# A change to a kernel

A Trainium2 kernel in Tile. Each change is traced through the code before it is run; then its result is given, and at the end why.

## The inputs

From the reference program:

~~~python
kernel_name = 'mk_conv_preact_d4_conv_nchw48_58f7f6'
~~~

The reference program's inputs, by name, type and shape:

~~~text
x: float32 [1, 48, 128, 128]
L0_conv_qkv_w: float32 [144, 48]
L0_conv_dw_w: float32 [144, 1, 3, 3]
L0_conv_proj_w: float32 [48, 48]
L0_conv_temperature: float32 [1, 1, 1]
L1_conv_down_w: float32 [48, 48, 5]
L1_conv_down_b: float32 [48]
L1_conv_right_w: float32 [48, 48, 5]
L1_conv_right_b: float32 [48]
L1_conv_left_w: float32 [48, 48, 5]
L1_conv_left_b: float32 [48]
L2_conv_w_hidden: float32 [288, 48, 1, 1]
L2_conv_b_hidden: float32 [288]
L2_conv_w_dw: float32 [288, 1, 3, 3]
L2_conv_b_dw: float32 [288]
L2_conv_gamma: float32 [96]
L2_conv_beta: float32 [96]
L2_conv_w_out: float32 [48, 96, 1, 1]
L2_conv_b_out: float32 [48]
L3_conv_A_log: float32 [192, 192]
L3_conv_D_param: float32 [192]
L3_conv_W_B: float32 [192, 192]
L3_conv_b_B: float32 [192]
L3_conv_W_C: float32 [192, 192]
L3_conv_b_C: float32 [192]
L3_conv_W_dt: float32 [192, 192]
L3_conv_b_dt: float32 [192]
~~~

## The kernel

This version passes the check below. Parts that the changes do not touch are left out, as marked.

~~~python
from contextlib import ExitStack
import numpy as np
import concourse.bass as bass
import concourse.tile as tile
from concourse import mybir
from concourse._compat import with_exitstack
F32 = mybir.dt.float32
F16 = mybir.dt.float16
AF = mybir.ActivationFunctionType
ALU = mybir.AluOpType
AX = mybir.AxisListType
PSUM = bass.MemoryType.PSUM
C = 48
H = W = 128
N = H * W
CH = 512
GAP = 49
SIGMOID_1 = 0.7310585786300049
class InOrder:
    def __init__(self, tc, engine):
        self.tc, self.engine, self.last = tc, engine, None
    def __getattr__(self, name):
        method = getattr(self.engine, name)
        def issue(*args, **kwargs):
            ins = method(*args, **kwargs).ins
            if self.last is not None:
                self.tc.add_manual_dep(
                    ins,
                    self.last.name,
# ... lines 30 to 34 left out
            self.last = ins
        return issue
def group_stats(nc, pool, psum, const, name="gn_ps"):
# ... lines 38 to 41 left out
    nc.tensor.matmul(pm, lhsT=gmat, rhs=mv[:, 0:1], start=True, stop=True)
    mean = pool.tile([C, 1], F32, name="gn_mean")
    nc.vector.tensor_copy(mean, pm)
    dev = pool.tile([C, 1], F32, name="gn_dev")
    nc.vector.tensor_sub(dev, mv[:, 0:1], mean)
    var = pool.tile([C, 1], F32, name="gn_var")
    nc.vector.scalar_tensor_tensor(var, dev, dev, mv[:, 1:2], ALU.mult, ALU.add)
    pv = psum.tile([C, 1], F32, name=name)
    nc.tensor.matmul(pv, lhsT=gmat, rhs=var, start=True, stop=True)
    std = pool.tile([C, 1], F32, name="gn_std")
    nc.vector.tensor_scalar_add(std, pv, 1e-5)
    nc.scalar.activation(std, std, AF.Sqrt)
    rstd = pool.tile([C, 1], F32, name="gn_rstd")
    nc.vector.reciprocal(rstd, std)
    return mean, rstd
def normalise(nc, out, in_, stats):
    mean, rstd = stats
# ... lines 59 to 75 stand in the diff
    wt = pool.tile([128, 4, cols], F32, name=name)
    nc.scalar.dma_start(wt.rearrange("c t o -> c (t o)"), dw)
    nc.vector.tensor_mul(wt, wt, w1)
    return wt
@with_exitstack
def attention(ctx, tc, xq, other, x1, const, ins):
    nc = tc.nc
    ident, blk, st = const["ident"], const["blk"], const["st"]
    NQ = N // CH
    HALF = N // 2
    kv = ctx.enter_context(tc.tile_pool(name="l0_kv", bufs=1))
    k = other[:, 0:HALF]
    v = other[:, HALF:N].rearrange("p (t c) -> p t c", c=64)
    proj = kv.tile([128, 64 + C], F32, name="proj")
    nc.vector.memset(proj, 0.0)
    for b in (0, 64):
        nc.sync.dma_start(proj[b : b + GAP, 0:C], ins["l0_proj"])
        nc.vector.memset(proj[b + 32 : b + 33, 64:], 1.0)
    temp = kv.tile([128, 1], F32, name="temp")
    nc.sync.dma_start(temp, ins["l0_temp"].to_broadcast([128, 1]))
# ... lines 96 to 100 left out
    with ExitStack() as a:
        act, pe = InOrder(tc, nc.scalar), InOrder(tc, nc.tensor)
        wp = a.enter_context(tc.tile_pool(name="l0_w", bufs=1))
        sp = a.enter_context(tc.tile_pool(name="l0_a", bufs=2))
        ps = a.enter_context(tc.tile_pool(name="l0_aps", bufs=4, space=PSUM))
        ps2 = a.enter_context(tc.tile_pool(name="l0_aps2", bufs=2, space=PSUM))
        ps1 = a.enter_context(tc.tile_pool(name="l0_aps1", bufs=1, space=PSUM))
        wt = packed_weights(nc, wp, "wt", ins["l0_w"], ins["l0_dw"], 192)
        for i in range(NQ):
            nc.vector.bn_stats(st[:, i, :], xq[0:C, i * CH : (i + 1) * CH])
        stats = group_stats(nc, wp, ps2, const, name="pss")
        R = 16
        NB = H // R
        S = W + 2
        bands = [wp.tile([128, R + 2, S], F32, name=f"band{i}") for i in range(2)]
        rests = [wp.tile([128, R, S], F32, name=f"rest{i}") for i in range(2)]
        for t in bands + rests:
            nc.gpsimd.memset(t, 0.0)
        def band(b):
            t, e = bands[b % 2], rests[b % 2]
            first = b * R - 1
            lo, hi = max(first, 0), min(first + R + 2, H)
            normalise(
                nc,
                t[0:C, lo - first : hi - first, 1 : W + 1],
                rows(xq[0:C, lo * W : hi * W]),
                stats,
            )
            if b == NB - 1:
                nc.gpsimd.memset(t[0:C, hi - first : hi - first + 1, :], 0.0)
# ... lines 131 to 135 left out
            flat = t.rearrange("c h w -> c (h w)")
            long = R * S - 2
            for n in range(2):
                for dx in range(3):
                    at = 64 * n + 16 * dx
                    nc.sync.dma_start(
                        e.rearrange("c h w -> c (h w)")[at : at + 16, 0:long],
                        flat[32:C, 2 * S + dx : 2 * S + dx + long],
                    )
            return t, e
        def conv(p, pv, te, y):
            t, e = te
            for n in range(2):
                for dx in range(3):
                    pe.matmul(
                        rows(p[n]),
                        lhsT=wt[:, dx, 0:128],
                        rhs=t[:, y + 4 * n : y + 4 * n + 4, dx : dx + W],
                        start=(dx == 0),
                        stop=False,
                    )
            def rest(out, n, c):
                at = 64 * n
                pe.matmul(
                    rows(out),
                    lhsT=wt[at : at + C, 3, c],
                    rhs=e[at : at + C, y + 4 * n : y + 4 * n + 4, 0:W],
                    start=False,
                    stop=True,
                )
            for n in range(2):
                rest(p[n], n, slice(0, 128))
            half = [pv[64 * n : 64 * n + 64] for n in range(2)]
            for dx in range(3):
                for n in range(2):
                    pe.matmul(
                        rows(half[n]),
                        lhsT=wt[:, dx, 128:192],
                        rhs=t[:, y + 4 * n : y + 4 * n + 4, dx : dx + W],
                        start=(dx == 0),
                        stop=False,
                    )
            for n in range(2):
                rest(half[n], n, slice(128, 192))
        def take(t0, p, pv):
            sqs, psss, nrms = [], [], []
            for n in range(2):
                sqs.append(sp.tile([128, CH], F32, name="sq"))
                act.activation(sqs[n], p[n], AF.Square)
            vt = sp.tile([128, CH], F32, name="vt")
            act.copy(vt, pv)
            for n in range(2):
                psss.append(ps2.tile([128, CH], F32, name="pss"))
                pe.matmul(psss[n], lhsT=blk, rhs=sqs[n], start=True, stop=True)
                nrms.append(sp.tile([128, CH], F32, name="nrm"))
                act.activation(nrms[n], psss[n], AF.Sqrt)
            pt = ps1.tile([128, 4, 2, 64], F32, name="pt")
            for i in range(4):
                pe.transpose(
                    pt[:, i].rearrange("t n c -> t (n c)"), vt[:, i * 128 : (i + 1) * 128], ident
                )
            kb = 64 * (t0 // HALF)
            tk = t0 % HALF
            left = []
            for n in range(2):
                nc.vector.tensor_scalar_max(nrms[n], nrms[n], 1e-12)
                rn = sp.tile([128, CH], F32, name="rn")
                nc.vector.reciprocal(rn, nrms[n])
                q = slice(t0 + n * CH, t0 + (n + 1) * CH)
                nc.vector.scalar_tensor_tensor(
                    xq[0:64, q], p[n][0:64], sgn[0:64], rn[0:64], ALU.mult, ALU.mult
                )
                left.append(q)
                nc.vector.tensor_mul(
                    k[kb : kb + 64, tk + n * CH : tk + (n + 1) * CH], p[n][64:128], rn[64:128]
                )
            nc.vector.tensor_copy(
                v[:, t0 // 128 : t0 // 128 + 8, :].rearrange("t (n i) c -> t i n c", n=2), pt
            )
            nc.gpsimd.memset(k[kb + 32 : kb + 33, tk : tk + 2 * CH], 1.0)
            nc.gpsimd.memset(v[:, t0 // 128 : t0 // 128 + 8, 32:33], 1.0)
            return left
        cur = band(0)
        left = []
        for b in range(NB):
            nxt = band(b + 1) if b + 1 < NB else None
            for y in range(0, R, 8):
                p = [ps.tile([128, CH], F32, name="p") for _ in range(2)]
                pv = ps1.tile([128, CH], F32, name="pv")
                conv(p, pv, cur, y)
                more = take((b * R + y) * W, p, pv)
                for q in left:
                    act.copy(xq[64:128, q], xq[0:64, q])
# ... lines 229 to 235 left out
        attend(tc, xq, k, v, x1, proj, absT, ident, st, ins, shifted=False)
    with near.Else():
        attend(tc, xq, k, v, x1, proj, absT, ident, st, ins, shifted=True)
@with_exitstack
def attend(ctx, tc, xq, k, v, x1, proj, absT, ident, st, ins, shifted):
# ... lines 241 to 246 left out
    ep = ctx.enter_context(tc.tile_pool(name="l0_e", bufs=2 * TOP))
    sp = ctx.enter_context(tc.tile_pool(name="l0_b", bufs=2))
# ... lines 249 to 342 left out
    for c in range(NQ):
        cols = slice(c * CH, (c + 1) * CH)
        if shifted and c + 1 < NQ:
            shift = Shift(c + 1)
        for n, run in enumerate(runs):
            es = [scores(cols, j) for j in run]
# ... lines 349 to 364 left out
            if n == 0:
                acc = ps_1.tile([128, CH], F32, name="acc")
            behind = [(acc, j, e) for j, e in zip(run, es)]
# ... lines 368 to 371 left out
def sweeps(ctx, tc, xq, other, x1, const, ins):
    nc = tc.nc
    pool = ctx.enter_context(tc.tile_pool(name="l1", bufs=1))
    ps1 = ctx.enter_context(tc.tile_pool(name="l1_ps1", bufs=1, space=PSUM))
    ps = ctx.enter_context(tc.tile_pool(name="l1_ps", bufs=2, space=PSUM))
    K = 64 + C
    E = 3
    S = W + 2 * E
    L = W + 1
    w = pool.tile([128, 3, 3, K], F32, name="w")
    nc.sync.dma_start(w, ins["l1_w"])
    wi = pool.tile([128, 3, K], F32, name="wi")
    nc.sync.dma_start(wi, ins["l1_wi"])
# ... lines 385 to 387 left out
    nc.gpsimd.memset(mask[64:128, W : W + 1], 0.0)
    t = other[:, 0 : S * S].rearrange("c (h s) -> c h s", s=S)
    u = xq[:, 0 : W * S].rearrange("c (w s) -> c w s", s=S)
    low, high = slice(0, E - 1), slice(S - E, S)
    def borders(b, lines):
        inside = slice(E - 1, E + W)
        nc.gpsimd.memset(b[32:64, lines, inside], 1.0)
# ... lines 395 to 397 left out
        nc.gpsimd.memset(b[64:K, lines, E + W - 1 : E + W], 0.0)
    borders(t, slice(E, E + H))
# ... lines 400 to 402 left out
    RN = 8
    for r in range(0, H, RN):
        for at, x in ((0, E), (64, E - 1)):
            nc.scalar.activation(
                t[at : at + C, E + r : E + r + RN, x : x + W],
                rows(xq[0:C, r * W : (r + RN) * W]),
# ... lines 409 to 412 left out
    borders(u, slice(0, W))
# ... lines 414 to 418 left out
    for h in range(1, H):
        steps.append((0, row(h), row(h), row(h - 1)))
    for h in range(H - 2, -1, -1):
        steps.append((0, row(h), row((h - 1) % H), row(h + 1)))
    for x in range(1, W):
        steps.append((1, col(x), col(x), col(x - 1)))
    for x in range(W - 2, -1, -1):
        steps.append((2, col(x), col(x), col(x + 1)))
    down, up, right = H - 1, 2 * (H - 1), 3 * (H - 1)
    def begin(n):
        which, _, inp, _ = steps[n]
        p = ps.tile([K, L], F32, name="p")
        nc.tensor.matmul(
            p, lhsT=wi[0:K, which, :], rhs=inp[0:K, E - 1 : E + W], start=True, stop=False
        )
        return p
    def turn(h):
        for at, y in ((0, E + h), (64, E + h - 1)):
            nc.scalar.copy(u[at : at + C, :, y], t[0:C, E + h, E : E + W])
    sums = {}
    for x, width in [(x, 16) for x in range(16, W, 16)] + [(8, 8), (4, 4), (0, 4)]:
        sums[x] = rows(other[0:C, 0:N])[:, :, x : x + width]
    todo, done = [], []
    def stretch():
        xr = todo.pop(0)
        nc.vector.bn_stats(const["st"][:, len(done), :], xr)
        done.append(xr)
    p = begin(0)
    for n, (which, out, inp, state) in enumerate(steps):
# ... lines 448 to 455 left out
        nxt = begin(n + 1) if n + 1 < len(steps) and n + 1 != up else None
        nc.vector.tensor_mul(out[0:K, E - 1 : E + W], p, mask[0:K])
        if n == down:
            turn(H - 1)
        if down <= n < up:
            turn(H - 2 - (n - down))
        if n + 1 == up:
            for r in range(0, N, 2048):
                nc.sync.dma_start(other[0:C, r : r + 2048], x1[:, r : r + 2048])
            nxt = begin(up)
        x = 4 * (H - 1) - 1 - n
        if n >= right and x in sums:
            xr = sums[x]
            nc.gpsimd.tensor_add(
                xr,
                xr,
                u[0:C, x : x + xr.shape[2], E : E + H].rearrange("c w h -> c h w"),
            )
            step = CH // xr.shape[2]
            todo += [xr[:, r : r + step] for r in range(0, H, step)]
        if n % 3 == 0 and len(todo) > 4:
            stretch()
        p = nxt
    while todo:
        stretch()
@with_exitstack
def patch_conv(ctx, tc, xq, other, const, ins):
    nc = tc.nc
# ... lines 484 to 508 stand in the diff
    nc.scalar.dma_start(beta, ins["l2_beta"].to_broadcast([128, C2]))
    wout = wp.tile([C2, C], F32, name="wout")
    nc.sync.dma_start(wout, ins["l2_wout"])
    bout = wp.tile([C, 1], F32, name="bout")
    nc.sync.dma_start(bout, ins["l2_bout"])
    def over_rows(ap):
# ... lines 515 to 591 stand in the diff
        y = sp.tile([128, G, C2], F32, name="y")
        nc.vector.tensor_sub(y, po, over_channels(mu))
        sq = sp.tile([128, G, C2], F32, name="sq")
        nc.scalar.activation(sq, y, AF.Square)
        var = sp.tile([128, G], F32, name="var")
        nc.vector.tensor_reduce(var, sq, AX.X, ALU.add)
        nc.vector.tensor_scalar(var, var, 1.0 / C2, 1e-5, ALU.mult, ALU.add)
        nc.scalar.activation(var, var, AF.Sqrt)
        nc.vector.reciprocal(var, var)
        nc.vector.tensor_mul(y, y, over_channels(var))
        nc.gpsimd.tensor_mul(y, y, over_rows(gamma))
        nc.gpsimd.tensor_add(y, y, over_rows(beta))
        nc.gpsimd.tensor_mul(y, y, qkv.pop(g)[:, :, 2 * C2 :])
        ys[g] = y
    def turn(g):
        y = ys.pop(g)
        pt = ps_o.tile([C2, G, 128], F32, name="po")
        for r in range(G):
            nc.tensor.transpose(pt[:, r, :], y[:, r, :], ident)
        yts[g] = sp.tile([C2, G, 128], F32, name="yt")
        nc.scalar.copy(yts[g], pt)
    def leave(g):
        pw = ps_o.tile([C, CH], F32, name="po")
        nc.tensor.matmul(
            pw, lhsT=wout, rhs=yts.pop(g).rearrange("c r w -> c (r w)"), start=True, stop=True
        )
        xc = xq[0:C, g * CH : (g + 1) * CH]
        nc.vector.scalar_tensor_tensor(xc, pw, bout, xc, ALU.add, ALU.add)
        nc.vector.bn_stats(const["st"][:, g, :], xc)
    NG = H // G
    fill(0)
    fill(RN)
    for g in range(NG + 3):
        if g % (RN // G) == 0 and (g // (RN // G) + 2) * RN < H:
            fill((g // (RN // G) + 2) * RN)
# ... lines 627 to 632 left out
        if g >= 3:
            turn(g - 3)
# ... lines 635 to 638 left out
        if g >= 3:
            leave(g - 3)
# ... lines 641 to 650 left out
def scan(ctx, tc, x3, const, ins, out):
    nc = tc.nc
    act, pe = InOrder(tc, nc.scalar), InOrder(tc, nc.tensor)
    ident = const["ident"]
    so = const["so"]
    C2 = 2 * C
    D = 4 * C
    L = CH
    NP = 2
    LC = NP * L
    NR = 16
    T = N // 4
    NCK = T // LC
    Q = D // 2
    P = 3
    NG = Q // P
    BK = 16
    NB = L // BK // 4
    wp = ctx.enter_context(tc.tile_pool(name="l3_w", bufs=1))
    ap = ctx.enter_context(tc.tile_pool(name="l3_a", bufs=2))
    sp = ctx.enter_context(tc.tile_pool(name="l3_s", bufs=1))
    hp = ctx.enter_context(tc.tile_pool(name="l3_h", bufs=2))
    bp = ctx.enter_context(tc.tile_pool(name="l3_b", bufs=3))
    ep = ctx.enter_context(tc.tile_pool(name="l3_e", bufs=2))
    dram = ctx.enter_context(tc.tile_pool(name="l3_y", bufs=1, space=bass.MemoryType.DRAM))
    dram2 = ctx.enter_context(tc.tile_pool(name="l3_dd", bufs=2, space=bass.MemoryType.DRAM))
    ps_a = ctx.enter_context(tc.tile_pool(name="l3_pa", bufs=2, space=PSUM))
    ps_y = ctx.enter_context(tc.tile_pool(name="l3_py", bufs=2, space=PSUM))
    ps_z = ctx.enter_context(tc.tile_pool(name="l3_pz", bufs=1, space=PSUM))
    ps_p = ctx.enter_context(tc.tile_pool(name="l3_pp", bufs=1, space=PSUM))
    def load(name, shape, eng):
        t = wp.tile(shape, F32, name=name)
        eng.dma_start(t, ins[f"l3_{name}"])
# ... lines 684 to 695 left out
    plus = ident[0:C2, 0:C2]
    minus = wp.tile([C2, C2], F32, name="minus")
    nc.scalar.mul(minus, plus, -1.0)
    sig = wp.tile([128, 128], F32, name="sig")
    nc.scalar.mul(sig, ident, SIGMOID_1)
    cw = wp.tile([128, 3, LC // BK, 2 * BK], F32, name="cw")
    nc.gpsimd.memset(cw, 0.0)
    carry = wp.tile([128, Q, 3], F32, name="carry")
    yd = dram.tile([D, T], F32, name="yd")
    yu = dram.tile([D, T], F32, name="yu")
# ... lines 706 to 708 left out
    def prepare(ci):
# ... lines 710 to 712 left out
        ct = sp.tile([128, 3, LC], F32, name="ct")
        us = []
        steps = []
        def first():
# ... lines 717 to 721 left out
            for part in range(NP):
                us.append(ap.tile([C2, 2, L], F32, name="xn"))
                src = x3[:, part * NR * W : (part + 1) * NR * W].rearrange(
                    "c (i a w) -> a c i w", a=2, w=W
                )
                raw = rows(ct[0:C2, part, :])
                for i in range(2):
                    nc.sync.dma_start(raw[i * C : (i + 1) * C], src[i])
            for part, x in enumerate(us):
                xi = rows(ct[0:C2, part, :]).rearrange("c i (j b) -> c i j b", b=2)
                xo = x.rearrange("c b (i j) -> c i j b", j=64)
                if part == 0:
                    act.activation(
                        xo, xi, AF.Identity, bias=so[:, 1:2], scale=so[:, 0:1]
                    )
                else:
                    nc.vector.tensor_scalar(xo, xi, so[:, 0:1], so[:, 1:2], ALU.mult, ALU.add)
            def both(lhsT, m):
                t = ps_a.tile([128, LC], F32, name="dA")
                for part, x in enumerate(us):
                    for b in range(2):
                        pe.matmul(
                            t[0:m, part * L : (part + 1) * L],
                            lhsT=lhsT(b),
                            rhs=x[:, b, :],
                            start=(b == 0),
                            stop=(b == 1),
                        )
                return t[0:m]
# ... lines 751 to 774 left out
            for b in range(2):
                for part, x in enumerate(us):
                    cols = slice(part * L, (part + 1) * L)
# ... lines 778 to 790 left out
        def accumulator():
            return ps_p.tile([128, L], F32, name="pp")
        def part_steps(part):
            r = {}
            tmp = ct
            cols = slice(part * L, (part + 1) * L)
            at = ci * NP + part
# ... lines 798 to 844 left out
            def total(b):
                def f():
                    r["z", b] = accumulator()
                    terms = (minus, w[:, b]), (plus, e[:, b]), (plus, ln[:, b]), (plus, dd[:, b, 1])
                    for n, (m, t) in enumerate(terms):
# ... lines 850 to 853 left out
            def take(b):
                return lambda: act.copy(dd[:, b, 0, :], r["z", b][0:C2])
# ... lines 856 to 861 left out
            def store():
                for i in range(2):
                    half = slice(i * C, (i + 1) * C)
                    for b in range(2):
                        nc.sync.dma_start(rep_by[i][:, b, :, cols], dd[half, b])
                    nc.sync.dma_start(yu_by[i][:, :, at * L : (at + 1) * L], e[half])
            def take_b(k):
                return lambda: act.activation(
                    bt[:, k, cols], r["b", k], AF.Identity, bias=bb[:, k : k + 1]
# ... lines 871 to 875 left out
            return [
# ... lines 877 to 891 left out
                [take(0), total(1)],
                [take(1)],
                [with_u, b_(0)],
                [take_b(0), b_(1)],
                [store, take_b(1), b_(2)],
                [take_b(2)],
            ]
        def place_c(h, k):
            half = slice(h * 64, (h + 1) * 64)
            return lambda: act.copy(
# ... lines 902 to 910 left out
        else:
            dd0 = sp.tile([C2, 2, 2, L], F32, name="dd")
            steps += part_steps(0) + part_steps(1)
        held = {}
        def project_c(part, k):
            def f():
                held["c"] = accumulator()
                for b in range(2):
                    pe.matmul(
                        held["c"],
                        lhsT=wc[:, b, k, :],
                        rhs=us[part][:, b, :],
# ... lines 923 to 926 left out
        def take_c(part, k):
            return lambda: act.activation(
                ct[:, k, part * L : (part + 1) * L], held["c"], AF.Identity, bias=bc[:, k : k + 1]
            )
        last = []
        for part in range(NP):
            for k in range(3):
                steps.append(last + [project_c(part, k)])
                last = [take_c(part, k)]
        steps.append(last)
        return {"bt": bt, "rep": rep}, steps, placing
    def contract(h, g, ci):
        ys = ep.tile([8, P, NP * NB, BK], F32, name="ys")
# ... lines 940 to 943 left out
        def products(part):
            def f():
                y[part] = ps_y.tile([128, NB * P * BK], F32, name="y")
                for q in range(NB):
                    for k in range(3):
                        for j in range(4):
                            m = (j * NP + part) * NB + q
                            pe.matmul(
                                y[part][
# ... lines 953 to 960 left out
        def hand_on():
            act.copy(carry[:, g * P : (g + 1) * P, :].unsqueeze(3), h[:, :, :, LC - 1 : LC])
        def take(part):
            return lambda: act.copy(ev[:, part], y[part])
        def pick():
# ... lines 966 to 970 left out
                        z[0][32 * half : 32 * half + 8, t * n : (t + 1) * n],
                        lhsT=sel[:, half * HB + t, :],
                        rhs=v[:, :, half * HB + t],
                        start=True,
                        stop=True,
                    )
        def leave(half):
            return lambda: act.copy(
                ys[:, :, :, half * HB : (half + 1) * HB].rearrange("m p q t -> m q p t"),
                z[0][32 * half : 32 * half + 8].rearrange("m (t q p) -> m q p t", t=HB, p=P),
            )
        def store():
            to = yd[g * 2 * P : (g + 1) * 2 * P, ci * LC : (ci + 1) * LC]
            to = to.rearrange("(p f) (j t) -> f j p t", f=2, j=4)
            for f in range(2):
                act.dma_start(to[f], ys[4 * f : 4 * f + 4].rearrange("m p q t -> m p (q t)"))
# ... lines 987 to 996 stand in the diff
            slots.update(finish(g))
        return slots
    def windows(t):
        return t.rearrange("d l -> (d l)").rearrange("(n t e) -> n t e", t=128, e=D)
    ends = []
    def finish(g):
        px = slice(g * CH, (g + 1) * CH)
        def read_u():
            yy, xo = ends[g % 4]
            nc.sync.dma_start(xo, x3[:, px])
            nc.sync.dma_start(yy[:, 1], windows(yu)[g])
        def read_d():
            nc.sync.dma_start(ends[g % 4][0][:, 0], windows(yd)[g])
# ... lines 1010 to 1036 stand in the diff
    for ci in range(NCK):
        r = ready
        if ci:
            steps = []
        for g in range(NG):
            h = hp.tile([128, P, 3, LC], F32, name="h")
            for slot in range(3 * P):
                p, k = divmod(slot, 3)
                i = g * P + p
                if place and (g, slot) in ((0, 6), (0, 7), (0, 8), (1, 0)):
                    place.pop(0)()
                if (g, slot) == (1, 1):
                    while place:
                        place.pop(0)()
                    if ci + 1 == NCK:
                        ct = sp.tile([128, 3, LC], F32, name="ct").rearrange("c k l -> c (k l)")
                        dd = sp.tile([C2, 2, 2, L], F32, name="dd").rearrange(
                            "c b s l -> c (b s) l"
                        )
                        for n in range(4):
                            yy = ct[:, n * 2 * D : (n + 1) * 2 * D]
                            ends.append((yy.rearrange("t (s e) -> t s e", e=D), dd[0:C, n]))
                for f in late.pop(slot, []):
# ... lines 1060 to 1062 left out
                if steps and slot in (3, 8):
                    for f in steps.pop(0):
                        f()
                if k == 0:
                    dt, du = (bp.tile([128, LC], F32, name=n) for n in ("dt", "du"))
                    for n, t in ((1, du), (0, dt)):
                        for f in range(2):
                            nc.sync.dma_start(
                                t[f * 64 : (f + 1) * 64],
                                r["rep"][2 * i + f, n : n + 1].to_broadcast([64, LC]),
                            )
                    for ks in [slice(0, 3)] if ci or i else [slice(n, n + 1) for n in range(3)]:
                        nc.gpsimd.tensor_mul(
                            h[:, p, ks],
                            du.unsqueeze(1).to_broadcast([128, ks.stop - ks.start, LC]),
                            r["bt"][:, ks],
# ... lines 1079 to 1081 left out
                nc.vector.tensor_tensor_scan(
# ... lines 1083 to 1087 left out
                    ALU.add,
# ... lines 1089 to 1092 left out
        while steps:
            for f in steps.pop(0):
# ... lines 1095 to 1101 left out
def tile_kernel(ctx: ExitStack, tc: tile.TileContext, ins: dict, out: bass.AP):
    nc = tc.nc
    cp = ctx.enter_context(tc.tile_pool(name="const", bufs=1))
    dram = ctx.enter_context(tc.tile_pool(name="x3", bufs=1, space=bass.MemoryType.DRAM))
    const = constants_on_chip(tc, cp, ins)
    x1 = dram.tile([C, N], F32, name="x1")
    x3 = dram.tile([C, N], F32, name="x3")
    with ExitStack() as image:
        xp = image.enter_context(tc.tile_pool(name="image", bufs=1))
        xa = xp.tile([128, W * (W + 6)], F32, name="xa")
        xb = xp.tile([128, (H + 6) * (W + 6)], F32, name="xb")
        for i in range(0, N, 2048):
            nc.sync.dma_start(xa[0:C, i : i + 2048], ins["x"][:, i : i + 2048])
        attention(tc, xa, xb, x1, const, ins)
        sweeps(tc, xa, xb, x1, const, ins)
        patch_conv(tc, xb, xa, const, ins)
        image_out(tc, xb, x3, const)
    scan(tc, x3, const, ins, out)
def constants_on_chip(tc, cp, ins):
    nc = tc.nc
    const = {}
    shapes = (("ident", [128, 128]), ("gmat", [C, C]), ("blk", [128, 128]), ("eye2", [C, 2 * C]))
    for name, shape in shapes:
        const[name] = cp.tile(shape, F32, name=name)
        nc.scalar.dma_start(const[name], ins[f"c_{name}"])
    const["so"] = cp.tile([2 * C, 2], F32, name="so")
    const["st"] = cp.tile([C, N // CH, 6], F32, name="st")
    return const
@with_exitstack
def image_out(ctx, tc, xq, x3, const):
    nc = tc.nc
    pool = ctx.enter_context(tc.tile_pool(name="io", bufs=1))
    psum = ctx.enter_context(tc.tile_pool(name="io_ps", bufs=1, space=PSUM))
    for i in range(0, N, 2048):
        nc.sync.dma_start(x3[:, i : i + 2048], xq[0:C, i : i + 2048])
    token_stats(tc, pool, psum, const)
def constants():
    gmat = np.kron(np.eye(C // 3), np.full((3, 3), 1.0 / 3.0))
    blk = np.zeros((128, 128))
    blk[:64, :64] = blk[64:, 64:] = 1.0
# ... lines 1142 to 1158 stand in the diff
    s = np.zeros((4, 2, 16, 16, 2, 4))
    for j in range(4):
        for h in range(2):
            for r in range(16):
                s[j, h, r, r, h, j] = 1.0
    return s.reshape(128, 16, 8)
def layout(i):
    def gapped(a):
        o = np.zeros((a.shape[0], 64), a.dtype)
        o[:, 0:32] = a[:, 0:32]
        o[:, 33:49] = a[:, 32:48]
        return o
    def qkvs(a):
        q, k, v = (gapped(a[:, n * C : (n + 1) * C]) for n in range(3))
        return np.concatenate([q, k, v], 1)
    a = {k: np.asarray(v) for k, v in i.items()}
    o = {"x": a["x"].reshape(C, N)}
    def both(a, at=(0, 64)):
        o = np.zeros((128, a.shape[1]), a.dtype)
        for b in at:
            o[b : b + a.shape[0]] = a
        return o
    def packed(w, dw):
        n = w.shape[0]
        m = 64 - n
        o = np.zeros((2, 128, 4, w.shape[1]), np.float32)
        parts = (0, slice(0, n)), (n, slice(0, m)), (64, slice(0, n)), (64 + n, slice(m, 2 * m))
        for (at, by), first in zip(parts, (0, 6, 3, 6)):
            size = by.stop - by.start
            o[0, at : at + size, 0:3] = w[by, None]
            o[1, at : at + size, 0:3] = dw[None, first : first + 3]
        size = n - 2 * m
        for at in (0, 64):
            for dx in range(3):
                rest = slice(at + dx * size, at + (dx + 1) * size)
                o[0, rest, 3] = w[2 * m :]
                o[1, rest, 3] = dw[6 + dx]
        return o.reshape(2, 128, -1)
    o["l0_w"], o["l0_dw"] = packed(
        qkvs(a["L0_conv_qkv_w"].T), qkvs(a["L0_conv_dw_w"].reshape(3 * C, 9).T)
    )
    o["l0_proj"] = gapped(a["L0_conv_proj_w"]).T[:GAP]
    o["l0_temp"] = a["L0_conv_temperature"].reshape(1, 1)
    sides = ("down", "right", "left")
    K = 64 + C
    o["l1_w"] = np.zeros((128, 3, 3, K), np.float32)
    o["l1_wi"] = np.zeros((128, 3, K), np.float32)
    for n, s in enumerate(sides):
        taps = a[f"L1_conv_{s}_w"].transpose(1, 2, 0)
        for copy, by_output in ((0, slice(0, C)), (1, slice(64, K))):
            for tap in range(5):
                i, odd = divmod(tap + copy, 2)
                at = 64 if odd else 0
                o["l1_w"][at : at + C, n, i, by_output] = taps[:, tap]
            at = 64 * copy
            o["l1_wi"][at : at + C, n, by_output] = np.eye(C)
# ... lines 1215 to 1225 stand in the diff
    o["l2_bout"] = a["L2_conv_b_out"][:, None]
    D = 4 * C
    al = a["L3_conv_A_log"].reshape(D // 2, 2, 3, 64)
    o["l3_a"] = al.transpose(1, 3, 2, 0).reshape(128, 3, D // 2)
    def by_row(v):
        v = v.reshape(C, 2, 2, *v.shape[1:])
        return v.transpose(1, 0, 2, *range(3, v.ndim)).reshape(2 * C, 2, *v.shape[3:])
    def twice(v):
        v = v.reshape(*v.shape[:-1], 3, 1, 64)
        return np.concatenate([v, v], -2).reshape(*v.shape[:-3], 3, 128)
    for s in ("B", "C"):
        o[f"l3_w{s.lower()}"] = twice(by_row(a[f"L3_conv_W_{s}"].T))
        o[f"l3_b{s.lower()}"] = twice(a[f"L3_conv_b_{s}"]).T
    wdt = by_row(a["L3_conv_W_dt"].T)
    wdt = by_row(wdt.reshape(-1, D).T).reshape(2 * C, 2, 2 * C, 2)
    o["l3_wdt"] = wdt.transpose(2, 3, 1, 0)
    o["l3_bdt"] = by_row(a["L3_conv_b_dt"])
    o["l3_dp"] = by_row(a["L3_conv_D_param"])
    return {k: np.ascontiguousarray(v) for k, v in o.items()}
def kernel(**inputs):
# ... lines 1246 to 1248 left out
    arrays, ins = {}, {}
    for name, a in {**layout(inputs), **constants()}.items():
        arrays[f"in_{name}_dram"] = a
        ins[name] = nc.dram_tensor(
# ... lines 1253 to 1255 left out
    with tile.TileContext(nc) as tc:
        tile_kernel(tc, ins, out)
    r = _run(nc, [arrays], core_ids=[0])
    return r.results[0]["out_0_dram"].reshape(1, C, H, W)
~~~

## The check

Each version is built for the chip and then run in the instruction-level simulator with its race detector on. The run must end, and the outputs must be finite and agree with the reference within bounds. A version can fail by a data race, a semaphore race, a deadlock, NaN or inf, wrong values, a read of memory that it has not written, or a refusal by the build. The simulator fills memory that was never written with NaN and refuses most reads of bytes that still belong to an earlier tile. Tile gives a tile its slot at its first write; tiles of one tag take their slots in the order in which the code first writes them, while other ready work may be reordered; a deadlock over slots is found when the kernel is built.

## Change 1, to the kernel above

~~~diff
--- before.py
+++ after.py
@@ -59,17 +59,6 @@
     nc.vector.tensor_scalar(out, in_, mean, rstd, ALU.subtract, ALU.mult)
 def rows(ap, n=W):
     return ap.rearrange("c (r w) -> c r w", w=n)
-def conv_weights(nc, pool, name, w, dw, cols):
-    w1 = pool.tile([128, cols], F32, name="w1")
-    nc.scalar.dma_start(w1, w)
-    wt = pool.tile([128, 6, cols], F32, name=name)
-    n = 3 * cols
-    flat = wt.rearrange("c t o -> c (t o)")
-    nc.scalar.dma_start(flat[0:64, 0:n], dw[:, 0:n].to_broadcast([64, n]))
-    nc.scalar.dma_start(flat[64:128, 0:n], dw[:, n : 2 * n].to_broadcast([64, n]))
-    nc.scalar.dma_start(flat[:, n:], dw[:, 2 * n :].to_broadcast([128, n]))
-    nc.vector.tensor_mul(wt, wt, w1.unsqueeze(1).to_broadcast([128, 6, cols]))
-    return wt
 def packed_weights(nc, pool, name, w, dw, cols):
     w1 = pool.tile([128, 4, cols], F32, name="w1")
     nc.scalar.dma_start(w1.rearrange("c t o -> c (t o)"), w)
@@ -484,25 +473,20 @@
     ident = const["ident"]
     C2, C6 = 2 * C, 6 * C
     G = 4
-    NF = 80
     wp = ctx.enter_context(tc.tile_pool(name="l2_w", bufs=1))
     vp = ctx.enter_context(tc.tile_pool(name="l2_v", bufs=4))
     sp = ctx.enter_context(tc.tile_pool(name="l2_s", bufs=2))
     ps_c = ctx.enter_context(tc.tile_pool(name="l2_pc", bufs=4, space=PSUM))
-    ps_f = ctx.enter_context(tc.tile_pool(name="l2_pf", bufs=2, space=PSUM))
+    ps_f = ctx.enter_context(tc.tile_pool(name="l2_pf", bufs=1, space=PSUM))
     ps_o = ctx.enter_context(tc.tile_pool(name="l2_po", bufs=2, space=PSUM))
-    wt = conv_weights(nc, wp, "wt", ins["l2_w"], ins["l2_dw"], C6)
+    wt = packed_weights(nc, wp, "wt", ins["l2_w"], ins["l2_dw"], C6)
     bdw = wp.tile([128, C6], F32, name="bdw")
     nc.sync.dma_start(bdw, ins["l2_bdw"])
     nc.vector.tensor_add(wt[:, 1, :], wt[:, 1, :], bdw)
-    fre = wp.tile([128, NF], F32, name="fre")
-    nc.sync.dma_start(fre, ins["c_fre"])
-    fim = wp.tile([128, NF], F32, name="fim")
-    nc.sync.dma_start(fim, ins["c_fim"])
-    gre = wp.tile([NF, 128], F32, name="gre")
-    nc.sync.dma_start(gre, ins["c_gre"])
-    gim = wp.tile([NF, 128], F32, name="gim")
-    nc.sync.dma_start(gim, ins["c_gim"])
+    fm = wp.tile([128, 2, 64], F32, name="fm")
+    nc.sync.dma_start(fm.rearrange("p f n -> p (f n)"), ins["c_fm"])
+    gm = wp.tile([128, 2, 64], F32, name="gm")
+    nc.sync.dma_start(gm.rearrange("p f n -> p (f n)"), ins["c_gm"])
     gamma = wp.tile([128, C2], F32, name="gamma")
     nc.scalar.dma_start(gamma, ins["l2_gamma"].to_broadcast([128, C2]))
     beta = wp.tile([128, C2], F32, name="beta")
@@ -515,77 +499,108 @@
         return ap.unsqueeze(1).to_broadcast([128, G, C2])
     def over_channels(ap):
         return ap.unsqueeze(2).to_broadcast([128, G, C2])
-    K2 = 64 + C + 1
-    xp = other[:, 0 : (H + 2) * (W + 2)].rearrange("c (h w) -> c h w", w=W + 2)
-    for at in (0, H + 1):
-        nc.gpsimd.memset(xp[:, at : at + 1, :], 0.0)
+    K1 = C + 1
+    SP = W + 2
+    RN = 8
+    M = 64 - K1
+    KR = 3 * (K1 - 2 * M)
+    xp = other[:, 0 : (H + 2) * SP].rearrange("c (h w) -> c h w", w=SP)
+    nc.gpsimd.memset(xp[:, 0:1, :], 0.0)
+    nc.gpsimd.memset(xp[:, H - 1 : H + 2, :], 0.0)
     for at in (0, W + 1):
         nc.gpsimd.memset(xp[:, 1 : H + 1, at : at + 1], 0.0)
-    nc.gpsimd.memset(xp[64:128, H : H + 1, :], 0.0)
     stats = group_stats(nc, wp, ps_f, const, name="f")
-    RN = 16
+    flat = xp.rearrange("c h w -> c (h w)")
+    rests = [wp.tile([128, RN, SP], F32, name=f"rest{i}") for i in range(3)]
+    def rest(y):
+        return rests[(y + 1) // RN % 3][:, (y + 1) % RN, 0:W]
     def fill(r):
-        for at in (0, 64):
-            up = 1 if at else 0
-            inside = xp[at : at + 64, 1 + r - up : 1 + RN + r - up, 1 : W + 1]
-            nc.gpsimd.memset(inside[32:64], 1.0)
-            normalise(nc, inside[0:C], rows(xq[0:C, r * W : (r + RN) * W]), stats)
-    qkv, kre, kim, prod, ys, yts = {}, {}, {}, {}, {}, {}
+        inside = xp[0:64, 1 + r : 1 + RN + r, 1 : W + 1]
+        nc.gpsimd.memset(inside[32:64], 1.0)
+        normalise(nc, inside[0:C], rows(xq[0:C, r * W : (r + RN) * W]), stats)
+        new = slice(r + 1, r + 1 + RN)
+        nc.sync.dma_start(xp[64 : 64 + K1, r : r + RN, :], xp[0:K1, new, :])
+        lo, hi = max(r - 1, 0), H if r + RN == H else r - 1 + RN
+        for n in range(2):
+            nc.sync.dma_start(
+                xp[64 * n + K1 : 64 * n + 64, lo:hi, :],
+                xp[M * n : M * n + M, lo + 2 : hi + 2, :],
+            )
+        e = rests[r // RN % 3].rearrange("c h w -> c (h w)")
+        size = KR // 3
+        long = RN * SP - 2
+        for n in range(2):
+            for dx in range(3):
+                at = 64 * n + size * dx
+                nc.sync.dma_start(
+                    e[at : at + size, 0:long],
+                    flat[2 * M : K1, (r + 1) * SP + dx : (r + 1) * SP + dx + long],
+                )
+    qkv, ks, prod, ys, yts = {}, {}, {}, {}, {}
     def convolve(g, half):
         if half == 0:
             qkv[g] = vp.tile([128, G, C6], F32, name="qkv")
         r0 = g * G + 2 * half
         pc = [ps_c.tile([128, C6], F32, name="pc") for _ in range(2)]
+        last = r0 + 2 == H
         for i in range(2):
             for dx in range(3):
                 nc.tensor.matmul(
                     pc[i],
-                    lhsT=xp[0:K2, r0 + i, dx : dx + W],
-                    rhs=wt[0:K2, dx, :],
+                    lhsT=xp[:, r0 + i, dx : dx + W],
+                    rhs=wt[:, dx, :],
                     start=(dx == 0),
-                    stop=False,
-                )
-        for dx in range(3):
-            for i in range(2):
-                at = 64 * i
-                nc.tensor.matmul(
-                    pc[i],
-                    lhsT=xp[at : at + C + 1, r0 + 2, dx : dx + W],
-                    rhs=wt[at : at + C + 1, 3 + dx, :],
-                    start=False,
-                    stop=(dx == 2),
-                )
+                    stop=(dx == 2 and i == 1 and last),
+                )
+        for i in range(1 if last else 2):
+            at = 64 * i
+            nc.tensor.matmul(
+                pc[i],
+                lhsT=rest(r0 + i)[at : at + KR],
+                rhs=wt[at : at + KR, 3, :],
+                start=False,
+                stop=True,
+            )
         for i in range(2):
             nc.scalar.copy(qkv[g][:, 2 * half + i, :], pc[i])
-    def dft(g, f, at):
-        p = ps_f.tile([NF, G, C2], F32, name="f")
-        nc.tensor.matmul(p, lhsT=f, rhs=qkv[g][:, :, at : at + C2], start=True, stop=True)
-        return p
+    def dft(g, at):
+        p = ps_f.tile([128, 2, CH], F32, name="f")
+        for patch in range(2):
+            here = slice(64 * patch, 64 * patch + 64)
+            for part in range(2):
+                nc.tensor.matmul(
+                    p[64 * part : 64 * part + 64, patch, 0 : G * C2].rearrange(
+                        "f (r c) -> f r c", c=C2
+                    ),
+                    lhsT=fm[here, part, :],
+                    rhs=qkv[g][here, :, at : at + C2],
+                    start=True,
+                    stop=True,
+                )
+        return p[:, :, 0 : G * C2]
     def keys(g):
-        pkr, pki = dft(g, fre, C2), dft(g, fim, C2)
-        kre[g] = sp.tile([NF, G, C2], F32, name="kr")
-        nc.scalar.copy(kre[g], pkr)
-        kim[g] = sp.tile([NF, G, C2], F32, name="ki")
-        nc.scalar.copy(kim[g], pki)
+        p = dft(g, C2)
+        ks[g] = [sp.tile([128, 2, G * C2], F32, name=n) for n in ("kn", "kx")]
+        nc.scalar.copy(ks[g][0], p)
+        for part in range(2):
+            here, there = (slice(64 * n, 64 * n + 64) for n in (part, 1 - part))
+            nc.scalar.copy(ks[g][1][here], p[there])
     def queries(g):
-        pqr, pqi = dft(g, fre, 0), dft(g, fim, 0)
-        kr, ki = kre.pop(g), kim.pop(g)
-        re = sp.tile([NF, G, C2], F32, name="re")
-        im = sp.tile([NF, G, C2], F32, name="im")
-        t0 = sp.tile([NF, G, C2], F32, name="t0")
-        t1 = sp.tile([NF, G, C2], F32, name="t1")
-        nc.vector.tensor_mul(re, pqr, kr)
-        nc.vector.tensor_mul(im, pqr, ki)
-        nc.vector.tensor_mul(t0, pqi, ki)
-        nc.vector.tensor_mul(t1, pqi, kr)
-        nc.gpsimd.tensor_sub(re, re, t0)
-        nc.gpsimd.tensor_add(im, im, t1)
-        prod[g] = (re, im)
+        p = dft(g, 0)
+        prod[g] = ks.pop(g)
+        for k in prod[g]:
+            nc.vector.tensor_mul(k, p, k)
     def back(g):
-        re, im = prod.pop(g)
         po = ps_o.tile([128, G, C2], F32, name="po")
-        nc.tensor.matmul(po, lhsT=gre, rhs=re, start=True, stop=False)
-        nc.tensor.matmul(po, lhsT=gim, rhs=im, start=False, stop=True)
+        for i, t in enumerate(prod.pop(g)):
+            for patch in range(2):
+                nc.tensor.matmul(
+                    po[64 * patch : 64 * patch + 64].rearrange("p r c -> p (r c)"),
+                    lhsT=gm[:, i, :],
+                    rhs=t[:, patch],
+                    start=(i == 0),
+                    stop=(i == 1),
+                )
         mu = sp.tile([128, G], F32, name="mu")
         nc.vector.tensor_reduce(mu, po, AX.X, ALU.add)
         nc.vector.tensor_scalar_mul(mu, mu, 1.0 / C2)
@@ -987,10 +1002,10 @@
         slots = {
             1: [products(0), products(1)],
             2: [hand_on],
-            5: [take(0)],
-            6: [take(1), pick],
-            8: [leave(0)],
-            9: [leave(1), store],
+            6: [take(0)],
+            7: [take(1), pick],
+            9: [leave(0)],
+            10: [leave(1), store],
         }
         if ci + 1 == NCK:
             slots[2] = []
@@ -1010,27 +1025,42 @@
         pt = {}
         def add():
             yy, xo = ends[g % 4]
-            pt[0] = ps_p.tile([C, CH], F32, name="pp")
-            pe.matmul(pt[0], lhsT=ident[0:C, 0:C], rhs=xo, start=True, stop=False)
-            by = pt[0].rearrange("c (i a j b) -> c a b i j", a=2, b=2, j=64)
+            pt[0] = ps_p.tile([64 + C, 2, 2, 64], F32, name="pp")
+            for b in range(2):
+                pe.matmul(
+                    pt[0][64 * b : 64 * b + C],
+                    lhsT=ident[0:C, 0:C],
+                    rhs=by_column(xo)[:, b],
+                    start=True,
+                    stop=False,
+                )
             for i in (1, 0):
                 values = yy[:, i].rearrange("t (c w) -> t w c", w=4)
-                for w in range(4):
-                    pe.matmul(
-                        by[:, w // 2, w % 2],
-                        lhsT=values[:, w, :],
-                        rhs=sig.rearrange("t (i j) -> t i j", j=64),
-                        start=False,
-                        stop=(i == 0 and w == 3),
-                    )
+                for a in range(2):
+                    for b in range(2):
+                        pe.matmul(
+                            pt[0][64 * b : 64 * b + C, :, a],
+                            lhsT=values[:, 2 * a + b, :],
+                            rhs=sig.rearrange("t (i j) -> t i j", j=64),
+                            start=False,
+                            stop=(i == 0 and a == 1),
+                        )
+        def by_column(t):
+            return t.rearrange("c (r j b) -> c b r j", j=64, b=2)
+        def take_out(b):
+            return lambda: act.copy(
+                by_column(ends[g % 4][1])[:, b],
+                pt[0][64 * b : 64 * b + C].rearrange("c i a j -> c (i a) j"),
+            )
         def write():
             nc.sync.dma_start(out[:, px], ends[g % 4][1])
         return {
             12: [read_u],
-            18: [read_d],
-            22: [add],
-            25: [lambda: act.copy(ends[g % 4][1], pt[0])],
-            32: [write],
+            17: [read_d],
+            18: [add],
+            21: [take_out(0)],
+            22: [take_out(1)],
+            29: [write],
         }
     ready, steps, place = prepare(0)
     late = {}
@@ -1142,17 +1172,21 @@
     p, f = np.arange(64), np.arange(40)
     turn = 2.0 * np.pi / 8.0 * (np.outer(p // 8, f // 5) + np.outer(p % 8, f % 5))
     weight = np.where((f % 5 == 0) | (f % 5 == 4), 1.0, 2.0) / 64.0
-    two = np.eye(2)
+    fm = np.zeros((2, 64, 2, 64))
+    fm[:, :, 0, :40] = np.cos(turn)
+    fm[:, :, 1, :40] = -np.sin(turn)
+    gm = np.zeros((2, 64, 2, 64))
+    gm[0, :40, 0] = (np.cos(turn) * weight).T
+    gm[1, :40, 0] = -gm[0, :40, 0]
+    gm[:, :40, 1] = (-np.sin(turn) * weight).T
     tables = {
         "c_ident": np.eye(128),
         "c_gmat": gmat,
         "c_eye2": np.concatenate([np.eye(C), np.eye(C)], 1),
         "l3_sel": selection(),
         "c_blk": blk,
-        "c_fre": np.kron(two, np.cos(turn)),
-        "c_fim": np.kron(two, -np.sin(turn)),
-        "c_gre": np.kron(two, (np.cos(turn) * weight).T),
-        "c_gim": np.kron(two, (-np.sin(turn) * weight).T),
+        "c_fm": fm.reshape(128, 128),
+        "c_gm": gm.reshape(128, 128),
     }
     return {name: np.ascontiguousarray(t, dtype=np.float32) for name, t in tables.items()}
 def selection():
@@ -1215,11 +1249,11 @@
             o["l1_wi"][C, n, by_output] = a[f"L1_conv_{s}_b"]
         o["l1_wi"][C, n, C] = 1.0
     C6 = 6 * C
-    o["l2_w"] = both(
-        np.concatenate([a["L2_conv_w_hidden"].reshape(C6, C).T, a["L2_conv_b_hidden"][None]], 0)
+    o["l2_w"], o["l2_dw"] = packed(
+        np.concatenate([a["L2_conv_w_hidden"].reshape(C6, C).T, a["L2_conv_b_hidden"][None]], 0),
+        a["L2_conv_w_dw"].reshape(C6, 9).T,
     )
     o["l2_bdw"] = both(a["L2_conv_b_dw"][None], (64 + C,))
-    o["l2_dw"] = a["L2_conv_w_dw"].reshape(C6, 9).T.reshape(1, -1)
     o["l2_gamma"] = a["L2_conv_gamma"][None]
     o["l2_beta"] = a["L2_conv_beta"][None]
     o["l2_wout"] = a["L2_conv_w_out"].reshape(C, 2 * C).T
~~~

### Trace

1. Hunks in order.
   - `conv_weights` is removed.
   - `patch_conv` loads weights by `packed_weights` (tags `w1`, `wt`, both [128,4,288]). `ps_f` goes to one buffer. `fm`/`gm` replace four tables.
   - `fill` uses RN=8, six or more DMAs, and three `rest` tiles. `convolve` contracts 128 partitions plus a 57-row rest.
   - `dft`, `keys`, `queries` and `back` pack real and imaginary parts on partition halves, and tag `f` becomes [128,2,512].
   - `contract` slots move from 5,6,8,9 to 6,7,9,10.
   - `finish` splits even and odd columns over `pp` partitions 0 and 64, with new slots 17, 18, 21, 22, 29.
   - Host tables change: `c_fm`, `c_gm`, and `l2_w`/`l2_dw` from `packed`.

2. Host weights. `packed` gets w of 49 rows, so n=49, m=15. Parts are 0:49 (taps 0..2), 49:64 (channels 0..14, taps 6..8), 64:113 (taps 3..5) and 113:128 (channels 15..29, taps 6..8). Slot 3 holds 19 channels (30..48) at 0,19,38 and 64,83,102. Reshaped, each is [128,1152], as `c (t o)` wants. `l2_bdw` sits on row 112 = 64+48, the ones channel at the middle row, and is added at dx=1. This agrees with the biased centre tap.

3. `fill(0)`. Ones go to xp[32:64, 1:9], then `normalise` overwrites 0:48. The DMA writes xp[64:113, 0:8] from rows 1..8. With lo=0, hi=7, rows 0..6 of 49:64 and 113:128 come from rows 2..8. Does the next ones memset destroy the shifted copies? `fill(8)` memsets rows 9..16 and its DMAs write rows 7..14, replacing leftover ones in rows 7 and 8. Nothing copied earlier is hit.

4. Last trip, r=120: lo=119, hi=128, sources 121..129. Row 129 is zero by `memset(xp[:, H - 1 : H + 2, :], 0.0)`, and rows 121..128 were just filled. Row 127 of 49:64 and 113:128 therefore gets zeros. Row and column borders travel with the full-row DMAs, so partitions 64:128 need no memset of their own. xp takes 16900 of 17152 elements.

5. Rest tiles. `e` row j holds xp row r+1+j; `rest(y)` picks image row y+1, i.e. xp row y+2, the bottom tap. `long` = 1038; the last read ends at 7*130+127 = 1037, inside it. At r=120 the source ends at 129*130 exactly. Reads take partitions 0:57 and 64:121, all written. `rest(127)` would wrap to block 0, but `range(1 if last else 2)` skips it, and its group closes through `stop=(dx == 2 and i == 1 and last)`.

6. Rest ring: loop g=2 fills r=24 into `rests[0]` (rows 0..7). Group 1 reads up to row 8; group 2 starts at row 9. The exact call positions of `convolve` are left out, but accesses of these tiles are ordered by Tile, and a convolve in its own trip g meets the right contents. Loop g=26 fills r=120, the last.

7. DFT. `fm[here, part, :]` has K=64, M=64. Could row tiles 0 and 64 write one bank together, a hardware collision that the Trainium skill's PSUM page describes? `p[..., patch, ...]` puts patch 0 in the first bank and patch 1 in the second, each 384 of 512 floats. The two parts in one bank are column tiles in separate quadrants. No shared bank exists between row tiles.

8. Arithmetic. `kn`=[kr;ki], `kx`=[ki;kr]. Times p: [qr·kr;qi·ki] and [qr·ki;qi·kr]. `gm` slot 0 is +cos, −cos; slot 1 is −sin for both. The sum equals the old gre·re + gim·im. Padded frequencies 40..63 are zero and finite. `tensor_mul(k, p, k)` has one PSUM input. `back` opens quadrants 0-1 and 2-3 separately with i=0, so neither clears the other.

9. PSUM: `pc` 4 + `f` 1×2 banks + `po` 2 = 8 banks, an exact fit. In `group_stats`, `tensor_copy(mean, pm)` comes before `pv`, so one `f` slot can turn over (the `pm` allocation is left out). `keys` copies are finished before `queries` needs the slot.

10. `kn`/`kx` now live from `keys` to `back` with two buffers. `keys(g)` needs `back(g-2)` complete. `turn(g-3)` requires back of that group by then, so with back one trip earlier it closes. The calling lines are left out; nothing printed forces a cycle.

11. SBUF bytes, padded to 32.
   - Constants 2400; images 68608+71840 = 140448.
   - `l2_w`: 9216+1152+1024+768+192+32+12480+about 192 = 25056.
   - `l2_v` 18432; `l2_s` 2×(6144+3072+2048+64) = 22656.
   - Total 208992, against about 212992. About 4000 bytes remain.

12. `contract` slots. With nine slots a group, 10 lands on the next group's 1, beside the new `products`. Does dropped work threaten? Old slot 18 shifted to 9 already met a new 9, so the left-out merge must keep both. `pick` at 7 needs `z` after leave(1) at 10, which is slot 1 of the following group: earlier. `products` at 1 follows the takes at 6 and 7.

13. `finish`. `store` at 10 precedes `read_d` at 17, on DRAM tile `yd`, rows 6g..6g+5, matching `windows(yd)[g]`. `add` at 18 takes the single `pp` after the previous take_out at 22−9 = 13. `ends` repeats after 36 slots: write 29 comes before read_u 48.

14. `add` layout. Pixels are (i a j b); `pt` is [i,a,j] per b, and `values[:, 2 * a + b, :]` agrees with the old w//2, w%2. `start=True` on 0:48 clears quadrants 0-1, and on 64:112 quadrants 2-3. The sizes agree, 256 = 4×64, but the output is [48,2,2,64] against a moving [48,4,64]. Would the build object? The Trainium skill does not say; element counts and streaming order are equal, so the arithmetic is right. Partitions 48:64 are never read.

15. `take_out(b)` writes [48,4,64] from [48,4,64]; both halves cover every column before `write`. Closures are resolved at call time, after `by_column` exists.

16. No fault follows from the printed lines. The riskiest new access is the shifted copy in 49:64 against the ones memset, closed by `lo, hi = max(r - 1, 0), ...` with the DMA after the memset. Remaining doubt lies in the unequal dimension split in `add`, the longer `kn`/`kx` lives and the thin SBUF margin. The forecast is a pass.

Verdict before the run: it passes the check (chance of passing: 82 in 100).

### Result

The version passed the check. It also gave the right result on a Trainium2 chip.

## Why change 1 passed

A near version was refused by the build:

~~~text
ValueError: Not enough space for pool "l2_s" with 34.125 kb per partition, max_allocated=0 in MemoryType.SB. There was 13.6875 kb per partition left
  Pool allocated at kernel.py:478
  line 1293, in kernel: tile_kernel(tc, ins, out)
~~~

From that version to this one:

~~~diff
--- before.py
+++ after.py
@@ -502,5 +502,5 @@
     K1 = C + 1
     SP = W + 2
-    RN = 16
+    RN = 8
     M = 64 - K1
     KR = 3 * (K1 - 2 * M)
@@ -521,9 +521,9 @@
         new = slice(r + 1, r + 1 + RN)
         nc.sync.dma_start(xp[64 : 64 + K1, r : r + RN, :], xp[0:K1, new, :])
-        lo = max(r - 1, 0)
+        lo, hi = max(r - 1, 0), H if r + RN == H else r - 1 + RN
         for n in range(2):
             nc.sync.dma_start(
-                xp[64 * n + K1 : 64 * n + 64, lo : r - 1 + RN, :],
-                xp[M * n : M * n + M, lo + 2 : r + 1 + RN, :],
+                xp[64 * n + K1 : 64 * n + 64, lo:hi, :],
+                xp[M * n : M * n + M, lo + 2 : hi + 2, :],
             )
         e = rests[r // RN % 3].rearrange("c h w -> c (h w)")
@@ -588,9 +588,7 @@
     def queries(g):
         p = dft(g, 0)
-        prod[g] = []
-        for n, k in zip(("p1", "p2"), ks.pop(g)):
-            t = sp.tile([128, 2, G * C2], F32, name=n)
-            nc.vector.tensor_mul(t, p, k)
-            prod[g].append(t)
+        prod[g] = ks.pop(g)
+        for k in prod[g]:
+            nc.vector.tensor_mul(k, p, k)
     def back(g):
         po = ps_o.tile([128, G, C2], F32, name="po")
~~~

SBUF space was the tightest point. The message asks 34.125 kb for `l2_s`, which is 34944 bytes: 2 × (four 3072-byte product tiles + `y` 1536 + `sq` 1536 + `yt` 2048 + 64). Only 13.6875 kb, 14016 bytes, was left.

`prod[g] = ks.pop(g)` with `nc.vector.tensor_mul(k, p, k)` drops the tags `p1` and `p2`, so the pool needs 22656 bytes. `RN = 8` halves the three `rests` tiles from 24960 to 12480 bytes, so 26496 are left and 3840 stay free. Neither edit is enough alone: 22656 exceeds 14016, and 34944 exceeds 26496. The deciding rule, that all open pools must fit, comes from the message.

The near version also ended its copy at `r - 1 + RN`, which at the last fill leaves out row 127. Partitions 49 to 63 there would keep the ones of `nc.gpsimd.memset(inside[32:64], 1.0)` and meet the weights of the bottom taps, giving wrong values in the last image row (not run). The `hi` that reaches `H` copies the zeros of row 129 over them.

The trace in hindsight. The forecast was right. Step 11 decided it: its sum leaves about 4000 bytes, while the message implies 3840. Steps 3 and 4 close the bottom row.

Step 5 is false in "`rest(127)` would wrap to block 0": `(y + 1) // RN % 3` is 16 % 3 = 1, so it would read row 0 of `rests[1]`. The skip by `range(1 if last else 2)` holds all the same.

Steps 6, 10 and 12 rest partly on left-out call and merge lines, and step 9 on the left-out `pm` allocation. The result settles the unequal dimension split in step 14, the longer life of `kn` and `kx`, and the space margin.

To carry over. When a change adds double-buffered tiles or shift copies beside large resident images, add up all open pools in bytes for the chosen block height, and check that the last block's copy also replaces the filler in the bottom row.
